# A change to a kernel

A Trainium2 kernel in raw Bass. Each change is traced through the code before it is run; then its result is given, and at the end why.

## The inputs

From the reference program:

~~~python
kernel_name = 'mk_decoder_preln_d1_seqx_r4_ad7e61'
~~~

The reference program's inputs, by name, type and shape:

~~~text
x: float32 [8, 256, 512]
ctx_2048: float32 [8, 256, 512]
L0_attn_Wq: float32 [512, 512]
L0_attn_bq: float32 [512]
L0_attn_Wk: float32 [512, 512]
L0_attn_bk: float32 [512]
L0_attn_Wv: float32 [512, 512]
L0_attn_bv: float32 [512]
L0_attn_Wo: float32 [512, 512]
L0_attn_bo: float32 [512]
L0_xattn_ssm_kernel: float32 [32, 512]
L0_xattn_D: float32 [32]
L0_ffn_Wr: float32 [512, 12]
L0_ffn_br: float32 [12]
L0_ffn_w1: float32 [12, 512, 1280]
L0_ffn_b1: float32 [12, 1280]
L0_ffn_w2: float32 [12, 1280, 512]
L0_ffn_b2: float32 [12, 512]
L0_ffn_Wp1: float32 [512, 256]
L0_ffn_bp1: float32 [256]
L0_ffn_Wp2: float32 [256, 1]
L0_ffn_bp2: float32 [1]
~~~

## The kernel

This version passes the check below. Parts that the changes do not touch are left out, as marked.

~~~python
from contextlib import ExitStack
import concourse.bass as bass
from concourse import mybir
F32 = mybir.dt.float32
F32R = mybir.dt.float32r
I32 = mybir.dt.int32
BF16 = mybir.dt.bfloat16
U32 = mybir.dt.uint32
ACT = mybir.ActivationFunctionType
ALU = mybir.AluOpType
AX_X = mybir.AxisListType.X
P = 128
B, S, D = 8, 256, 512
KD = D // P
TPB = S // P
NT = B * TPB
HEADS = 16
HD = D // HEADS
START, RECENT = 26, 64
NK = START + RECENT
SCALE = float(HD) ** -0.5
EPS = 1e-5
SH = 32
CH = 8
LB = D // P
ND = 5
# ... lines 27 to 32 stand in the diff
E, TOPK = 12, 3
FF = 1280
KF = FF // P
NTILE = NT * TOPK + (E * (P - 1)) // P
PAIRS = NTILE // 2 - 1
TRASH = NT * P
WS = KD * FF + KF * D
WC = 512
NCHUNK = WS // WC
N1 = KD * FF // WC
NSTAGE = 4
NPART = 4
WQ = WS // NPART
PER = NCHUNK // NPART
C_ID = 0
C_UP = C_ID + P
C_ONE = C_UP + P
C_IOTA = C_ONE + P
C_ROPE = C_IOTA + P
C_LOW = C_ROPE + 3 * HD
C_TOK = C_LOW + E * E
C_TRASH = C_TOK + NT
HALVES = 2
BH = B // HALVES
C_GRP = C_TRASH + 1
NCONST = C_GRP + 2 * BH - 1
def view(ap, off, dims):
    return bass.AP(tensor=ap.tensor, offset=ap.offset + off, ap=[ap.ap[0]] + [list(d) for d in dims])
def bc(ap, n):
    return bass.AP(tensor=ap.tensor, offset=ap.offset, ap=[list(d) for d in ap.ap] + [[0, n]])
class Steps:
    def __init__(self, eng, sem, base=0):
        self.eng, self.sem, self.base, self.n = eng, sem, base, 0
    def do(self, ins):
        self.n += 1
        ins.then_inc(self.sem, 1)
        self.eng.wait_ge(self.sem, self.base + self.n)
def attention(nc, xs, cst, x, wqT, wkT, wvT, woT, bq, bk, bv, bo, consts, qe, taps, diag, kpad):
    with ExitStack() as ctx:
        def sb(name, shape, dt=F32):
            return ctx.enter_context(nc.sbuf_tensor(name, shape, dt))
        def psum(name, shape):
            return ctx.enter_context(nc.psum_tensor(name, shape, F32))
        def sem(name):
            return ctx.enter_context(nc.semaphore(name))
        wq, wk, wv, wo = (sb(n, [P, KD * D]) for n in ("wq", "wk", "wv", "wo"))
        bias_q, bias_k, bias_v, bias_o = (sb(n, [P, D]) for n in ("bias_q", "bias_k", "bias_v", "bias_o"))
        stats = sb("stats", [P, NT, 6])
        mv = sb("mv", [P, NT, 2])
        rstd = sb("rstd", [P, NT])
        xn = sb("xn", [P, TPB, D])
        xT = sb("xT", [P, TPB, KD, P])
# ... lines 85 to 103 left out
        power = sb("power", [P, TPB])
# ... lines 105 to 114 left out
        var_ready = sem("var_ready")
        std_ready = sem("std_ready")
        xn_ready = sem("xn_ready")
        xt_done = sem("xt_done")
# ... lines 119 to 132 left out
        dve_step = sem("dve_step")
        pool_step = sem("pool_step")
        stats_done = sem("stats_done")
# ... lines 136 to 162 left out
        block = ctx.enter_context(nc.Block())
        @block.sync
        def _(sp):
            xt = x.rearrange("b (t p) d -> p (b t) d", p=P)
            for i in range(4):
                sp.dma_start(xs[:, 4 * i:4 * i + 4, :], xt[:, 4 * i:4 * i + 4, :]).then_inc(x_in[i], 16)
            for w, src, s in ((wq, wqT, wq_in), (wk, wkT, wk_in), (wv, wvT, wv_in), (wo, woT, wo_in)):
                sp.dma_start(w[:].rearrange("p (k n) -> p k n", k=KD),
                             src.rearrange("(k p) n -> p k n", p=P)).then_inc(s, 16)
            sp.dma_start(dd[:], diag.rearrange("(h a) -> h a", a=1)).then_inc(taps_in, 16)
            sp.wait_ge(pad_zero, 1)
            sp.dma_start(kp[:, P - 1:P - 1 + D], taps).then_inc(taps_in, 16)
            sp.wait_ge(pad_ready, 1)
            sp.dma_start(kpad, kp).then_inc(pad_out, 16)
            sp.wait_ge(pad_out, 16)
        @block.scalar
        def _(act):
            act.dma_start(cst[:], consts).then_inc(c_in, 16)
            for t, src in ((bias_q, bq), (bias_k, bk), (bias_v, bv), (bias_o, bo)):
                act.dma_start(t[:], src.partition_broadcast(P)).then_inc(b_in, 16)
            act.wait_ge(var_ready, 1)
            nc.scalar.activation(rstd[:], rstd[:], ACT.Sqrt).then_inc(std_ready, 1)
# ... lines 185 to 189 left out
            def evac_x(b, t):
                lo, hi, at = ((0, START, 0), (P - RECENT, P, START))[t]
                act.wait_ge(xt_done, 2 * b + t + 1)
                ps = ps_t[:].rearrange("p (k n) -> p k n", k=KD)
                nc.scalar.activation(xkT[:, :, at:at + hi - lo], ps[:, :, lo:hi], ACT.Copy)
                nc.scalar.activation(xT[:, t], ps, ACT.Copy).then_inc(t_evac, 1)
# ... lines 196 to 276 left out
            def inverse_std(b):
                pool.wait_ge(var1_ready, b + 1)
                nc.gpsimd.tensor_tensor(rstd1[:], rstd1[:], power[:], ALU.pow).then_inc(rstd1_ready, 1)
# ... lines 280 to 308 left out
        def _(dve):
# ... lines 310 to 324 left out
            def normalise(b, t):
                if not isinstance(b, int) or b:
                    dve.wait_ge(xt_done, 2 * b + t - 1)
                i = 2 * b + t
                nc.vector.tensor_scalar(xn[:, t], xs[:, i], mv[:, i, 0:1], rstd[:, bass.ds(i, 1)],
                                        ALU.subtract, ALU.mult).then_inc(xn_ready, 1)
# ... lines 331 to 412 left out
            nc.vector.tensor_tensor(kp[:, P - 1:P], kp[:, P - 1:P], dd[:], ALU.add).then_inc(pad_ready, 1)
# ... lines 414 to 427 left out
        def _(pe):
            pe.wait_ge(c_in, 16)
            ident = cst[:, C_ID:C_ID + P]
# ... lines 431 to 436 left out
            def transposes(idx, done, src, rows):
                free_t(idx)
                for k in range(KD):
                    last = nc.tensor.transpose(ps_t[:, k * P:k * P + rows], src[0:rows, k * P:(k + 1) * P],
                                               ident[0:rows, 0:rows])
                last.then_inc(done, 1)
            def x_t(b, t):
                pe.wait_ge(xn_ready, 2 * b + t + 1)
                transposes(t_xt(b, t), xt_done, xn[:, t], P)
# ... lines 446 to 485 left out
            def p_v(b, t):
# ... lines 487 to 490 left out
                for k in range(KD):
                    for g in range(4):
                        head, at = 4 * k + g, (4 * g + k) * P
# ... lines 494 to 496 left out
            def batch(b, late, x_next, last):
# ... lines 498 to 524 left out
                if x_next:
                    x_t(b + 2, 0)
                w_o(b, 1, last)
            x_t(0, 0)
            x_t(0, 1)
            pe.wait_ge(wq_in, 16)
            project(0, 0, bank_qkv0[0])
            project(0, 1, bank_qkv0[1])
            pe.wait_ge(wk_in, 16)
            project(0, 2, bank_qkv0[2])
            pe.wait_ge(wv_in, 16)
            project(0, 3, bank_qkv0[3])
            for j in range(3):
                qk_t(0, j)
            pe.wait_ge(wo_in, 16)
            x_t(1, 0)
            batch(0, False, True, False)
            with pe.Fori(1, B - 2) as b:
                batch(b, True, True, False)
            batch(B - 2, True, False, False)
# ... lines 545 to 829 stand in the diff
        def sb(name, shape, dt=F32):
            return ctx.enter_context(nc.sbuf_tensor(name, shape, dt))
        def psum(name, shape):
            return ctx.enter_context(nc.psum_tensor(name, shape, F32))
        def sem(name):
            return ctx.enter_context(nc.semaphore(name))
        TE = NT * E
        ex = sb("ex", [P, NT, E])
        rank = sb("rank", [P, NT, E])
        sel = sb("sel", [P, NT, E])
        ew = sb("ew", [P, NT, E])
        slot = sb("slot", [P, NT, E])
        before = sb("before", [P, 2, NT + 1, E])
        col = sb("col", [P, 2, NT])
        cnt = sb("cnt", [P, 6, E])
        slot3 = sb("slot3", [P, TOPK, NT])
        slot3_i = sb("slot3_i", [P, 3, TOPK * NT], I32)
# ... lines 847 to 849 left out
        PLACE, TILE = NT * P, NT * NTILE
# ... lines 851 to 853 left out
        ps_c = psum("ps_c", [P, 512])
        ps_m = psum("ps_m", [P, 512])
        ps_r = psum("ps_r2", [P, 1, 512])
        dve_step = sem("dve_step_r")
# ... lines 858 to 864 left out
        def value_hot(k):
            at = 2 * PLACE + (k % 2) * 2 * TILE
            return hot[:, at:at + 2 * TILE]
        block = ctx.enter_context(nc.Block())
        @block.sync
        def _(sp):
            sp.dma_start(b2_sb[:, 0], bass.AP(tensor=b2.tensor, offset=0, ap=[[0, P], [1, D]])).then_inc(b2_in, 16)
            for q in range(NPART):
                sp.dma_start(w_lo[:, 0, q * WQ:(q + 1) * WQ].bitcast(F32), wcat[0, :, q * WQ:(q + 1) * WQ])\
                    .then_inc(w_in[q], 16)
            sp.wait_ge(b2_in, 16)
            for q in range(NPART):
                sp.wait_ge(w_in[q], 16)
        @block.scalar
        def _(act):
            def exp(n):
                act.wait_ge(exp_in, n + 1)
                nc.scalar.activation(ex[:], ex[:], ACT.Exp).then_inc(exp_out, 1)
            def upper(q):
                act.wait_ge(w_in[q], 16)
                nc.scalar.activation(w_hi[:, 0, q * WQ:(q + 1) * WQ], w_lo[:, 0, q * WQ:(q + 1) * WQ].bitcast(F32),
                                     ACT.Copy).then_inc(cast, 1)
            exp(0)
            upper(0)
            exp(1)
            for q in range(1, NPART):
                upper(q)
        @block.tensor
        def _(pe):
# ... lines 894 to 908 left out
        def _(dve):
            v = nc.vector
            steps = Steps(dve, dve_step)
# ... lines 912 to 919 left out
            v.tensor_tensor(ex[:], prob[:], bc(mx, E), ALU.subtract).then_inc(exp_in, 1)
# ... lines 921 to 936 left out
            v.tensor_tensor(ex[:], prob[:], bc(mx, E), ALU.subtract).then_inc(exp_in, 1)
# ... lines 938 to 941 left out
            v.tensor_tensor(ew[:], ex[:], bc(den, E), ALU.mult).then_inc(sel_ready, 1)
# ... lines 943 to 1027 left out
        def sb(name, shape, dt=F32):
            return ctx.enter_context(nc.sbuf_tensor(name, shape, dt))
        def psum(name, shape):
            return ctx.enter_context(nc.psum_tensor(name, shape, F32))
        def sem(name):
            return ctx.enter_context(nc.semaphore(name))
# ... lines 1034 to 1046 left out
        ps_x = psum("ps_xd", [P, 512])
# ... lines 1048 to 1066 left out
        added = sem("added")
        w_rounded = sem("w_rounded")
        block = ctx.enter_context(nc.Block())
# ... lines 1070 to 1187 left out
            def evac_x(i):
                act.wait_ge(x_done, i + 1)
                act.wait_ge(xl_ready, i + 1)
                nc.scalar.activation(xf[:], ps_x[:], ACT.Copy)
                nc.scalar.activation(xh[:], ps_x[:], ACT.Copy).then_inc(xh_ready, 1)
# ... lines 1193 to 1237 left out
            def x_t(i, j, par):
                pe.wait_ge(g_in[par], 16 * j + 16)
                pe.wait_ge(xh_ready, i + 1)
                for k in range(KD):
                    last = nc.tensor.transpose(ps_x[:, k * P:(k + 1) * P], xg[:, par, k * P:(k + 1) * P], ident)
                last.then_inc(x_done, 1)
# ... lines 1244 to 1297 left out
def finish(nc, cst, x2, x2_in, acc, wp1, bp1, wp2, bp2, out):
    PH = wp1.shape[1]
    KP = PH // P
    with ExitStack() as ctx:
        def sb(name, shape, dt=F32):
            return ctx.enter_context(nc.sbuf_tensor(name, shape, dt))
        def psum(name):
            return ctx.enter_context(nc.psum_tensor(name, [P, HALVES, 512], F32))
        def sem(name):
            return ctx.enter_context(nc.semaphore(name))
# ... lines 1308 to 1318 left out
        small_in = sem("small_in_e")
# ... lines 1320 to 1323 left out
        z_done, z_ready, e_ready, step, gated, stored = (
            sem(n) for n in ("z_done", "z_ready", "e_ready", "step_e", "gated", "stored"))
        block = ctx.enter_context(nc.Block())
        @block.sync
        def _(sp):
            src = acc.rearrange("(t p) d -> p t d", p=P)
            for b in range(B):
                sp.dma_start(o[:, TPB * b:TPB * (b + 1)], src[:, TPB * b:TPB * (b + 1)]).then_inc(o_in[b], 16)
            dst = out.rearrange("b (t p) d -> p (b t) d", p=P)
            for b in range(B):
                sp.wait_ge(gated, TPB * (b + 1))
                sp.dma_start(dst[:, TPB * b:TPB * (b + 1)], o[:, TPB * b:TPB * (b + 1)]).then_inc(stored, 16)
            sp.wait_ge(stored, 16 * B)
        @block.scalar
        def _(act):
            act.dma_start(bp1_sb[:], bp1).then_inc(small_in, 16)
            act.dma_start(wp2_sb[:], wp2).then_inc(small_in, 16)
            act.dma_start(bp2_sb[:], bp2.partition_broadcast(P)).then_inc(small_in, 16)
            act.dma_start(wp1_sb[:], wp1.rearrange("(k p) n -> p k n", p=P)).then_inc(small_in, 16)
            for h in range(HALVES):
# ... lines 1344 to 1346 left out
                nc.scalar.activation(pooled[:], ps_pool[0:BH, h], ACT.Copy, scale=1.0 / S).then_inc(pooled_ready, 1)
                act.wait_ge(pt_done, h + 1)
                nc.scalar.activation(pooled_t[:, h], ps_pt[:, h, 0:KD * BH], ACT.Copy).then_inc(pt_ready, 1)
                act.wait_ge(small_in, 64)
                act.wait_ge(hid_done, h + 1)
                for c in range(KP):
                    last = nc.scalar.activation(hid[:, h, c], ps_hid[:, h, c * BH:(c + 1) * BH], ACT.Relu,
                                                bias=bp1_sb[:, c:c + 1])
# ... lines 1355 to 1357 left out
                nc.scalar.activation(zh, zh, ACT.Exp, scale=-1.0).then_inc(e_ready, 1)
        @block.tensor
        def _(pe):
            ident = cst[0:BH, C_ID:C_ID + BH]
            def pool_half(h):
                for b in range(h * BH, (h + 1) * BH):
                    pe.wait_ge(o_in[b], 16)
                    at = C_GRP + BH - 1 - b % BH
# ... lines 1366 to 1369 left out
            def gate_half(h):
# ... lines 1371 to 1374 left out
                pe.wait_ge(small_in, 64)
# ... lines 1376 to 1391 left out
        def _(dve):
            do = Steps(dve, step).do
            dve.wait_ge(small_in, 64)
            nc.vector.tensor_copy(wp2_b[:], bc(wp2_sb[:], P)).then_inc(wide, 1)
            dve.wait_ge(x2_in, 16 * HALVES)
            for h in range(HALVES):
                zh = z[:, h * BH:(h + 1) * BH]
                dve.wait_ge(z_done, h + 1)
                nc.vector.tensor_scalar(zh, ps_z[:, h, 0:BH], bp2_sb[:], None, ALU.add).then_inc(z_ready, 1)
                dve.wait_ge(e_ready, h + 1)
                do(nc.vector.tensor_scalar(zh, zh, 1.0, None, ALU.add))
                do(nc.vector.reciprocal(zh, zh))
                do(nc.vector.tensor_scalar(zh, zh, 0.7, -0.8, ALU.is_gt, ALU.mult))
                do(nc.vector.tensor_scalar(zh, zh, 1.0, None, ALU.add))
                for i in range(h * NT // HALVES, (h + 1) * NT // HALVES):
                    if i % TPB == 0:
                        dve.wait_ge(o_in[i // TPB], 16)
                    b = i // TPB
                    nc.vector.scalar_tensor_tensor(o[:, i], o[:, i], z[:, b:b + 1], x2[:, i],
                                                   ALU.mult, ALU.add).then_inc(gated, 1)
def decoder_layer(nc, out, **a):
    with ExitStack() as ctx:
        def sb(stack, name, shape, dt=F32):
            return stack.enter_context(nc.sbuf_tensor(name, shape, dt))
        cst = sb(ctx, "cst", [P, NCONST])
        tabs = (sb(ctx, "gidx", [P, NTILE], U32), sb(ctx, "sidx", [P, NTILE], U32), sb(ctx, "wt", [P, NTILE]),
                sb(ctx, "eid", [1, NTILE], I32), sb(ctx, "tstart_i", [1, E], I32), sb(ctx, "wexp", [P, E]))
        b1_sb = sb(ctx, "b1_sb", [P, E * KF])
        kpad = nc.dram_tensor("kpad", (SH, KPAD), F32, kind="Internal").ap()
        x2d = nc.dram_tensor("x2d", (NT * P, D), F32, kind="Internal").ap()
        xnd = nc.dram_tensor("xnd", (NT * P, D), F32, kind="Internal").ap()
        acc = nc.dram_tensor("acc", (NT * P + P, D), F32, kind="Internal").ap()
        with ExitStack() as mid:
            prob = sb(mid, "prob", [P, NT, E])
            with ExitStack() as early:
                xs = sb(early, "xs", [P, NT, D])
                qe = sb(early, "qe", [P, LB * B * SH * QE])
                attention(nc, xs, cst, a["x"], a["L0_attn_Wq"], a["L0_attn_Wk"], a["L0_attn_Wv"], a["L0_attn_Wo"],
# ... lines 1430 to 1438 stand in the diff
                x2_in = late.enter_context(nc.semaphore("x2_in"))
                x2 = w_hi[:, 0, 0:NT * D].bitcast(F32).rearrange("p (t d) -> p t d", d=D)
                with ExitStack() as busy:
                    def right(name, shape, dt=F32):
                        return busy.enter_context(nc.sbuf_tensor(name, shape, dt, side="right"))
                    stage = right("stage", [P, NSTAGE, WC])
                    b2_sb = right("b2_sb", [P, 2, D])
                    stage_in = [busy.enter_context(nc.semaphore(f"stage_in{i}")) for i in range(NSTAGE)]
                    split_done = busy.enter_context(nc.semaphore("split_done"))
                    b2_in = busy.enter_context(nc.semaphore("b2_in"))
                    b2_ready = busy.enter_context(nc.semaphore("b2_ready"))
                    route(nc, cst, prob, w_hi, w_lo, split_done, a["wcat"], a["L0_ffn_b2"], b2_sb,
                          b2_in, b2_ready, tabs)
                    experts(nc, cst, w_hi, w_lo, stage, stage_in, split_done, a["wcat"], a["L0_ffn_b2"], b2_sb, b2_in,
                            b2_ready, b1_sb, xnd, x2d, x2, x2_in, acc, tabs)
                finish(nc, cst, x2, x2_in, acc, a["L0_ffn_Wp1"], a["L0_ffn_bp1"], a["L0_ffn_Wp2"], a["L0_ffn_bp2"], out)
def const_table():
    import numpy as np
    c = np.zeros((P, NCONST), np.float32)
    p = np.arange(P)
    c[:, C_ID:C_ID + P] = p[:, None] == p[None]
# ... lines 1460 to 1462 left out
    theta = (np.float32(1.0) / np.float32(10000.0) ** (np.arange(0, HD, 2, dtype=np.float32) / np.float32(HD)))
    key_pos = np.where(p < START, p, S - NK + p)
    for j, pos in enumerate((p, P + p, key_pos)):
        angle = (pos.astype(np.float32)[:, None] * theta[None]).astype(np.float32)
        c[:, C_ROPE + j * HD:C_ROPE + j * HD + HD // 2] = np.cos(angle)
        c[:, C_ROPE + j * HD + HD // 2:C_ROPE + (j + 1) * HD] = np.sin(angle)
# ... lines 1469 to 1500 left out
~~~

## The check

Each version is built for the chip and then run in the instruction-level simulator with its race detector on. The run must end, and the outputs must be finite and agree with the reference within bounds. A version can fail by a data race, a semaphore race, a deadlock, NaN or inf, wrong values, a read of memory that it has not written, or a refusal by the build. The simulator fills memory that was never written with NaN and refuses most reads of bytes that still belong to an earlier tile. The race detector takes semaphore waits and drains, with what follows from them, as order. Queue order serves between TensorE's matmuls and transposes, except in the row-tile case below; on another engine it does not order a compute instruction's write after an earlier compute instruction's read, whatever the distance. It also counts as data races, when nothing orders them, two engines on one PSUM bank and 32-partition quadrant, reads included; two matmuls from different row tiles of one tiling mode into one bank and quadrant; and two Pool instructions in which different Q7 cores both read or both write the same 16 partitions, the cores being counted from each operand's start partition. A wait on an engine's compute instruction covers its earlier compute instructions. Most reads of SBUF or PSUM bytes last written under another tensor's name are refused, padding included.

## Change 1, to the kernel above

~~~diff
--- before.py
+++ after.py
@@ -27,6 +27,12 @@
 CE = CH + ND - 1
 WRAP = CH - ND
 YE = (WRAP + CH) * ND
+NEAR = CH * (ND - 1)
+FAR = CH // 2
+NPAIR = NEAR + FAR
+SPAN = 512 // B
+HALF = SH // 2
+GROUP = 4
 NKV = 4
 QE = 2 * CH
 KPAD = 640
@@ -545,285 +551,371 @@
             batch(B - 1, True, False, True)
             n_t(B - 1, 0)
             n_t(B - 1, 1)
-def convolution(nc, qe, res, ctx_rev, kpad):
+def convolution(nc, xs, cst, qe, res, ctx_rev, kpad, prob, wr, br, b1, b1_sb, x2d, xnd, acc):
     with ExitStack() as ctx:
         def sb(name, shape, dt=F32):
             return ctx.enter_context(nc.sbuf_tensor(name, shape, dt))
-        def psum(name, shape):
-            return ctx.enter_context(nc.psum_tensor(name, shape, F32))
         def sem(name):
             return ctx.enter_context(nc.semaphore(name))
-        NCOL = B * ND * CH
+        NCOL = B * NPAIR
         toe = sb("toe", [P, 2, D])
         cc = sb("cc", [P, 2, LB * B * CE])
         kv = sb("kv", [P, NKV, LB * NCOL])
         ye = sb("ye", [P, 2, LB * B * YE])
         prod = sb("prod", [P, LB * B * CH * CH])
-        ps = psum("ps_b", [P, 8, 512])
+        stats = sb("stats_c", [P, NT, 6])
+        mv = sb("mv_c", [P, NT, 2])
+        rstd = sb("rstd_c", [P, NT])
+        nmr = sb("nmr_c", [P, NT])
+        power = sb("power_c", [P, 1])
+        wr_sb = sb("wr_sb", [P, KD, HD])
+        br_sb = sb("br_sb", [P, E])
+        xn = sb("xn_c", [P, 2, D])
+        xT = sb("xT_c", [P, B, KD * P])
+        added = sb("added_c", [P, D])
+        lT = sb("lT", [P, P])
+        zeros = added
+        ps = ctx.enter_context(nc.psum_tensor("ps_b", [P, 8, 512], F32))
         toe_in = [sem("toe_in0"), sem("toe_in1")]
         cc_in = [sem("cc_in0"), sem("cc_in1")]
         kv_ready = sem("kv_ready")
         conv_done = sem("conv_done")
         ye_ready = sem("ye_ready")
+        bank_free = sem("bank_free")
+        added_ready = sem("added_ready")
         prod_ready = sem("prod_ready")
         res_ready = sem("res_ready")
+        small_in, zeroed, acc_out = sem("small_in"), sem("zeroed"), sem("acc_out")
+        rt_done = sem("rt_done")
+        x2_ready = sem("x2_ready")
+        stats_done, aggr = sem("stats_done_c"), sem("aggr_c")
+        scaled = sem("scaled")
+        rstd_ready, nmr_ready = sem("rstd_ready_c"), sem("nmr_ready_c")
+        xn_ready = sem("xn_ready_c")
+        xt_done = sem("xt_done_c")
+        xt_evac = sem("xt_evac_c")
+        lt_done = sem("lt_done")
+        lt_evac = sem("lt_evac")
+        logit_done = sem("logit_done")
+        logit_read = sem("logit_read")
+        xn_out = [sem("xn_out0"), sem("xn_out1")]
+        x2_out = sem("x2_out")
+        def token_tile(n):
+            return TPB * n if n < B else TPB * (n - B) + 1
+        IN_SUMS, IN_TURNED = 7, 5
+        def gap_view(half):
+            return view(ps[:], half * LB * 512 + NPAIR, [[512, LB], [SPAN, B], [1, P // B]])
+        def gap_slot(half, l):
+            return view(ps[:], (half * LB + l) * 512 + NPAIR, [[SPAN, B], [1, P // B]])
+        def sums_slot(n, l):
+            return gap_slot(0, l) if n < IN_SUMS else ps[:, n % 2, l * P:(l + 1) * P]
+        def turned_slot(n, k):
+            return gap_slot(1, k) if n < IN_TURNED else ps[:, 2 + n % 2, k * P:(k + 1) * P]
+        def split_row(ap):
+            return view(ap, 0, [[P, LB], [P // B, B], [1, P // B]])
+        lt, lg = ps[:, 4], ps[:, 5]
         block = ctx.enter_context(nc.Block())
         @block.sync
         def _(sp):
-            def load_toe(h, par, first):
-                at = h * KPAD
-                if not first:
-                    at, n = sp.snap(at), sp.snap(h + 1)
-                    sp.wait_ge(conv_done, n)
-                sp.dma_start(toe[:, par], bass.AP(tensor=kpad.tensor, offset=at, ap=[[1, P], [1, D]]))\
-                    .then_inc(toe_in[par], 16)
-            def load_cc(h, par, first):
+            def load_toe(h):
+                if h > 1:
+                    sp.wait_ge(conv_done, h - 1)
+                sp.dma_start(toe[:, h % 2], bass.AP(tensor=kpad.tensor, offset=h * KPAD, ap=[[1, P], [1, D]]))\
+                    .then_inc(toe_in[h % 2], 16)
+            def load_cc(h):
+                if h > 1:
+                    sp.wait_ge(kv_ready, h - 1)
                 row = h * (P * LB * B * CE)
-                if not first:
-                    row, n = sp.snap(row), sp.snap(h + 1)
-                    sp.wait_ge(kv_ready, n)
-                sp.dma_start(cc[:, par], bass.AP(tensor=ctx_rev.tensor, offset=row,
-                                                 ap=[[LB * B * CE, P], [1, LB * B * CE]])).then_inc(cc_in[par], 16)
-            load_cc(0, 0, True)
-            load_cc(1, 1, True)
-            load_toe(0, 0, True)
-            load_toe(1, 1, True)
-            sp.wait_ge(kv_ready, 3)
-            load_cc(2, 0, True)
-            with sp.Fori(1, SH // 2 - 1) as i:
-                load_toe(2 * i, 0, False)
-                load_cc(2 * i + 1, 1, False)
-                load_toe(2 * i + 1, 1, False)
-                load_cc(2 * i + 2, 0, False)
-            sp.wait_ge(conv_done, SH - 1)
-            load_toe(SH - 2, 0, True)
-            sp.wait_ge(kv_ready, SH)
-            load_cc(SH - 1, 1, True)
-            sp.wait_ge(conv_done, SH)
-            load_toe(SH - 1, 1, True)
+                sp.dma_start(cc[:, h % 2], bass.AP(tensor=ctx_rev.tensor, offset=row,
+                                                   ap=[[LB * B * CE, P], [1, LB * B * CE]])).then_inc(cc_in[h % 2], 16)
+            def store(n):
+                rows = slice(token_tile(n) * P, (token_tile(n) + 1) * P)
+                sp.wait_ge(x2_ready, n + 1)
+                sp.dma_start(x2d[rows], xs[:, token_tile(n)]).then_inc(x2_out, 16)
+                sp.wait_ge(xn_ready, n + 1)
+                sp.dma_start(xnd[rows], xn[:, n % 2]).then_inc(xn_out[n % 2], 16)
+            load_cc(0)
+            load_cc(1)
+            load_toe(0)
+            load_toe(1)
+            load_cc(2)
+            sp.wait_ge(zeroed, 1)
+            sp.dma_start(wr_sb[:, :, 0:E], wr.rearrange("(k p) e -> p k e", p=P)).then_inc(small_in, 16)
+            sp.dma_start(br_sb[:], br.partition_broadcast(P)).then_inc(small_in, 16)
+            sp.dma_start(b1_sb[:], b1).then_inc(small_in, 16)
+            stored = 0
+            for h in range(2, SH):
+                load_toe(h)
+                if h + 1 < SH:
+                    load_cc(h + 1)
+                if h == HALF + 7 + 2 * stored:
+                    store(stored)
+                    stored += 1
+            for n in range(stored, NT):
+                store(n)
+            sp.wait_ge(x2_out, 16 * NT)
+            sp.wait_ge(xn_out[0], 8 * NT)
+            sp.wait_ge(xn_out[1], 8 * NT)
+            sp.wait_ge(small_in, 48)
         @block.gpsimd
         def _(pool):
-            pool.sem_inc(kv_ready, 2)
-            def multiply(h, buf, free):
-                pool.wait_ge(cc_in[buf % 2], h * 8 + (16 - 8 * (buf % 2)))
-                if free:
-                    pool.wait_ge(prod_ready, h)
-                c = cc[:, buf % 2]
+            def multiply(h):
+                pool.wait_ge(cc_in[h % 2], 16 * (h // 2 + 1))
+                if h > 2:
+                    pool.wait_ge(prod_ready, h - 2)
+                if h >= NKV:
+                    pool.wait_ge(conv_done, h - NKV + 1)
+                buf = h % NKV
+                c = cc[:, h % 2]
                 nc.gpsimd.tensor_tensor(
-                    view(kv[:, buf], 0, [[ND * CH, LB * B], [ND, CH], [1, ND]]),
-                    view(c, 0, [[CE, LB * B], [1, CH], [0, ND]]),
-                    view(c, 0, [[CE, LB * B], [1, CH], [1, ND]]), ALU.mult).then_inc(kv_ready, 1)
-            for h in range(NKV):
-                multiply(h, h, h == NKV - 1)
-            with pool.Fori(1, SH // NKV) as i:
-                for buf in range(NKV):
-                    multiply(NKV * i + buf, buf, True)
+                    view(kv[:, buf], NEAR, [[NPAIR, LB * B], [1, FAR]]),
+                    view(c, 0, [[CE, LB * B], [1, FAR]]),
+                    view(c, FAR, [[CE, LB * B], [1, FAR]]), ALU.mult)
+                nc.gpsimd.tensor_tensor(
+                    view(kv[:, buf], 0, [[NPAIR, LB * B], [ND - 1, CH], [1, ND - 1]]),
+                    view(c, 0, [[CE, LB * B], [1, CH], [0, ND - 1]]),
+                    view(c, 0, [[CE, LB * B], [1, CH], [1, ND - 1]]), ALU.mult).then_inc(kv_ready, 1)
+            def inverse_std(n):
+                pool.wait_ge(aggr, n + 1)
+                r = rstd[:, n:n + 1]
+                nc.gpsimd.tensor_scalar(r, mv[:, n, 1:2], EPS, None, ALU.add).then_inc(scaled, 1)
+                pool.wait_ge(scaled, 2 * n + 1)
+                nc.gpsimd.tensor_tensor(r, r, power[:], ALU.pow).then_inc(rstd_ready, 1)
+                pool.wait_ge(rstd_ready, n + 1)
+                m = nmr[:, n:n + 1]
+                nc.gpsimd.tensor_tensor(m, mv[:, n, 0:1], r, ALU.mult).then_inc(scaled, 1)
+                pool.wait_ge(scaled, 2 * n + 2)
+                nc.gpsimd.tensor_scalar(m, m, -1.0, None, ALU.mult).then_inc(nmr_ready, 1)
+            nc.gpsimd.memset(wr_sb[:], 0.0)
+            nc.gpsimd.memset(power[:], -0.5)
+            nc.gpsimd.memset(zeros[:], 0.0).then_inc(zeroed, 1)
+            pool.wait_ge(zeroed, 1)
+            for h in range(SH):
+                multiply(h)
+                if h == NKV - 1:
+                    pool.dma_start(acc.rearrange("(t p) d -> p t d", p=P), view(zeros[:], 0, [[0, NT + 1], [1, D]]))\
+                        .then_inc(acc_out, 16)
+                n, odd = divmod(h - HALF - 5, 2)
+                if 0 <= n and not odd:
+                    inverse_std(n)
+            for n in range((SH - HALF - 4) // 2, NT):
+                inverse_std(n)
+            pool.wait_ge(acc_out, 16)
         @block.scalar
         def _(act):
-            act.sem_inc(ye_ready, 2)
-            def evacuate(h, par):
-                act.wait_ge(conv_done, h + 3)
-                act.wait_ge(prod_ready, h + 1)
-                for at, src, n in ((0, (CH - WRAP) * ND, WRAP * ND), (WRAP * ND, 0, CH * ND)):
-                    ins = nc.scalar.activation(
-                        view(ye[:, par], at, [[B * YE, LB], [YE, B], [1, n]]),
-                        view(ps[:], 4 * par * 512 + src, [[512, LB], [CH * ND, B], [1, n]]), ACT.Copy)
-                ins.then_inc(ye_ready, 1)
-            with act.Fori(0, SH // 2) as i:
-                evacuate(2 * i, 0)
-                evacuate(2 * i + 1, 1)
+            def evacuate(h):
+                par, near = h % 2, ND - 1
+                act.wait_ge(conv_done, h + 1)
+                if h > 1:
+                    act.wait_ge(prod_ready, h - 1)
+                for at, src, n in ((0, (CH - WRAP) * near, WRAP), (WRAP * ND, 0, CH)):
+                    nc.scalar.activation(
+                        view(ye[:, par], at, [[YE, LB * B], [ND, n], [1, near]]),
+                        view(ps[:], 4 * par * 512 + src, [[SPAN, LB * B], [near, n], [1, near]]), ACT.Copy)
+                nc.scalar.activation(
+                    view(ye[:, par], WRAP * ND + near, [[YE, LB * B], [FAR * ND, 2], [ND, FAR]]),
+                    view(ps[:], 4 * par * 512 + NEAR, [[SPAN, LB * B], [0, 2], [1, FAR]]), ACT.Copy)\
+                    .then_inc(ye_ready, 1)
+            def normalise(n):
+                act.wait_ge(nmr_ready, n + 1)
+                if n > 1:
+                    act.wait_ge(xt_done, n - 1)
+                    act.wait_ge(xn_out[n % 2], 16 * (n // 2))
+                nc.scalar.activation(xn[:, n % 2], xs[:, token_tile(n)], ACT.Identity, bias=nmr[:, n:n + 1],
+                                     scale=rstd[:, n:n + 1]).then_inc(xn_ready, 1)
+            def evac_x(n):
+                act.wait_ge(xt_done, n + 1)
+                if n >= B:
+                    act.wait_ge(lt_done, n // GROUP - 1)
+                if n < IN_TURNED:
+                    ins = nc.scalar.activation(split_row(xT[:, n % B]), gap_view(1), ACT.Copy)
+                else:
+                    ins = nc.scalar.activation(xT[:, n % B], ps[:, 2 + n % 2], ACT.Copy)
+                ins.then_inc(xt_evac, 1)
+                return ins
+            def evac_sums(n):
+                act.wait_ge(rt_done, n + 1)
+                if n:
+                    act.wait_ge(x2_ready, n)
+                else:
+                    act.wait_ge(acc_out, 16)
+                nc.scalar.activation(split_row(added[:]), gap_view(0), ACT.Copy).then_inc(added_ready, 1)
+            def evac_lt(g):
+                act.wait_ge(lt_done, g + 1)
+                if g:
+                    act.wait_ge(logit_done, g)
+                nc.scalar.activation(lT[:], lt[:, 0:P], ACT.Copy).then_inc(lt_evac, 1)
+            for h in range(SH):
+                evacuate(h)
+                n, odd = divmod(h - HALF - 2, 2)
+                if 0 <= n and not odd:
+                    evac_sums(n)
+                m, odd = divmod(h - HALF - 7, 2)
+                if 0 <= m and not odd:
+                    evac_x(m)
+                act.sem_inc(bank_free, 1)
+                n, odd = divmod(h - HALF - 4, 2)
+                if 0 <= n and not odd:
+                    normalise(n)
+            evac_x(5)
+            normalise(6)
+            evac_lt(0)
+            evac_x(6)
+            normalise(7)
+            evac_x(7)
+            normalise(8)
+            evac_lt(1)
+            for n in range(8, 12):
+                normalise(n + 1)
+                evac_x(n)
+            evac_lt(2)
+            for n in range(12, NT):
+                if n + 1 < NT:
+                    normalise(n + 1)
+                evac_x(n)
+            evac_lt(3)
         @block.tensor
         def _(pe):
-            pe.sem_inc(conv_done, 2)
-            def convolve(h, buf):
-                par = buf % 2
-                pe.wait_ge(toe_in[par], h * 8 + (16 - 8 * par))
-                pe.wait_ge(kv_ready, h + 3)
-                pe.wait_ge(ye_ready, h + 1)
+            ident = cst[:, C_ID:C_ID + P]
+            def free_banks(h):
+                if h > 1:
+                    pe.wait_ge(bank_free, h - 1)
+            def convolve(h):
+                par, buf = h % 2, h % NKV
+                pe.wait_ge(toe_in[par], 16 * (h // 2 + 1))
+                pe.wait_ge(kv_ready, h + 1)
+                free_banks(h)
                 for l in range(LB):
                     for m in range(l + 1):
-                        last = nc.tensor.matmul(ps[:, 4 * par + l, 0:NCOL], toe[:, par, (l - m) * P:(l - m + 1) * P],
+                        last = nc.tensor.matmul(view(ps[:], (4 * par + l) * 512, [[SPAN, B], [1, NPAIR]]),
+                                                toe[:, par, (l - m) * P:(l - m + 1) * P],
                                                 kv[:, buf, m * NCOL:(m + 1) * NCOL],
                                                 start=(m == 0), stop=(m == l))
                 last.then_inc(conv_done, 1)
-            with pe.Fori(0, SH // NKV) as i:
-                for buf in range(NKV):
-                    convolve(NKV * i + buf, buf)
+            def sum_t(n):
+                pe.wait_ge(res_ready, HALF if n < B else SH)
+                free_banks(min(HALF + 2 + 2 * n, SH))
+                if n > IN_SUMS + 1:
+                    pe.wait_ge(x2_ready, n - 1)
+                b, t = divmod(token_tile(n), TPB)
+                for l in range(LB):
+                    at = (l * B + b) * S + t * P
+                    last = nc.tensor.transpose(sums_slot(n, l), res[:, at:at + P], ident)
+                last.then_inc(rt_done, 1)
+            def x_t(n):
+                pe.wait_ge(xn_ready, n + 1)
+                free_banks(HALF + 7 + 2 * n if n < IN_TURNED else SH)
+                if n > IN_TURNED + 1:
+                    pe.wait_ge(xt_evac, n - 1)
+                for k in range(KD):
+                    last = nc.tensor.transpose(turned_slot(n, k), xn[:, n % 2, k * P:(k + 1) * P], ident)
+                last.then_inc(xt_done, 1)
+            def logits_t(g):
+                pe.wait_ge(xt_evac, GROUP * (g + 1))
+                pe.wait_ge(small_in, 48)
+                free_banks(SH + 1)
+                if g:
+                    pe.wait_ge(lt_evac, g)
+                for k in range(KD):
+                    for m in range(GROUP):
+                        last = nc.tensor.matmul(lt[m * HD:(m + 1) * HD, 0:P], wr_sb[:, k],
+                                                xT[:, (g % 2) * GROUP + m, k * P:(k + 1) * P],
+                                                start=(k == 0), stop=(k == KD - 1))
+                last.then_inc(lt_done, 1)
+            def logits(g):
+                pe.wait_ge(lt_evac, g + 1)
+                if g:
+                    pe.wait_ge(logit_read, g)
+                nc.tensor.transpose(lg[:, 0:P], lT[:], ident).then_inc(logit_done, 1)
+            for h in range(SH):
+                n, odd = divmod(h - HALF - 2, 2)
+                if 0 <= n and not odd:
+                    sum_t(n)
+                n, odd = divmod(h - HALF - 7, 2)
+                if 0 <= n and not odd:
+                    x_t(n)
+                convolve(h)
+            sum_t(7)
+            x_t(5)
+            logits_t(0)
+            x_t(6)
+            logits(0)
+            sum_t(8)
+            x_t(7)
+            sum_t(9)
+            logits_t(1)
+            sum_t(10)
+            logits(1)
+            for n in range(8, 12):
+                x_t(n)
+                sum_t(n + 3)
+            logits_t(2)
+            x_t(12)
+            sum_t(15)
+            logits(2)
+            for n in range(13, NT):
+                x_t(n)
+            logits_t(3)
+            logits(3)
         @block.vector
         def _(dve):
-            dve.sem_inc(prod_ready, 2)
-            def contract(h, par):
-                dve.wait_ge(ye_ready, h + 3)
+            v = nc.vector
+            def contract(h):
+                par = h % 2
+                dve.wait_ge(ye_ready, h + 1)
                 q = qe[:]
                 y = ye[:, par]
                 o = prod[:]
                 lb_q, lb_y, lb_o = [SH * QE, LB * B], [YE, LB * B], [CH * CH, LB * B]
-                nc.vector.tensor_tensor(view(o, 0, [lb_o, [CH, CH], [1, ND]]),
-                                        view(y, WRAP * ND, [lb_y, [ND, CH], [1, ND]]),
-                                        view(q, h * QE, [lb_q, [1, CH], [1, ND]]), ALU.mult)
-                nc.vector.tensor_tensor(view(o, ND, [lb_o, [CH, CH], [1, WRAP]]),
-                                        view(y, WRAP, [lb_y, [ND, CH], [ND - 1, WRAP]]),
-                                        view(q, h * QE + CH - WRAP, [lb_q, [1, CH], [1, WRAP]]), ALU.mult)\
+                v.tensor_tensor(view(o, 0, [lb_o, [CH, CH], [1, ND]]),
+                                view(y, WRAP * ND, [lb_y, [ND, CH], [1, ND]]),
+                                view(q, h * QE, [lb_q, [1, CH], [1, ND]]), ALU.mult)
+                v.tensor_tensor(view(o, ND, [lb_o, [CH, CH], [1, WRAP]]),
+                                view(y, WRAP, [lb_y, [ND, CH], [ND - 1, WRAP]]),
+                                view(q, h * QE + CH - WRAP, [lb_q, [1, CH], [1, WRAP]]), ALU.mult)\
                     .then_inc(prod_ready, 1)
-                dve.wait_ge(prod_ready, h + 3)
-                nc.vector.tensor_reduce(view(res[:], h * CH, [[S, LB * B], [1, CH]]),
-                                        view(o, 0, [lb_o, [CH, CH], [1, CH]]), AX_X, ALU.add).then_inc(res_ready, 1)
+                dve.wait_ge(prod_ready, h + 1)
+                v.tensor_reduce(view(res[:], h * CH, [[S, LB * B], [1, CH]]),
+                                view(o, 0, [lb_o, [CH, CH], [1, CH]]), AX_X, ALU.add).then_inc(res_ready, 1)
                 dve.wait_ge(res_ready, h + 1)
-            with dve.Fori(0, SH // 2) as i:
-                contract(2 * i, 0)
-                contract(2 * i + 1, 1)
+            def add_conv(n):
+                x2 = xs[:, token_tile(n)]
+                if n < IN_SUMS:
+                    dve.wait_ge(added_ready, n + 1)
+                    v.tensor_tensor(x2, x2, added[:], ALU.add).then_inc(x2_ready, 1)
+                else:
+                    dve.wait_ge(rt_done, n + 1)
+                    v.tensor_tensor(x2, x2, ps[:, n % 2], ALU.add).then_inc(x2_ready, 1)
+                dve.wait_ge(x2_ready, n + 1)
+                v.bn_stats(stats[:, n], x2).then_inc(stats_done, 1)
+                dve.wait_ge(stats_done, n + 1)
+                v.bn_aggr(mv[:, n], stats[:, n]).then_inc(aggr, 1)
+            def take_logits(g):
+                dve.wait_ge(logit_done, g + 1)
+                first = token_tile(GROUP * g)
+                v.tensor_tensor(view(prob[:], first * E, [[TPB * E, GROUP], [1, E]]),
+                                view(lg, 0, [[HD, GROUP], [1, E]]),
+                                view(br_sb[:], 0, [[0, GROUP], [1, E]]), ALU.add).then_inc(logit_read, 1)
+            for h in range(SH):
+                contract(h)
+                n, odd = divmod(h - HALF - 2, 2)
+                if 0 <= n and not odd:
+                    add_conv(n)
+            for n in range(7, 10):
+                add_conv(n)
+            take_logits(0)
+            for n in range(10, 13):
+                add_conv(n)
+            take_logits(1)
+            for n in range(13, NT):
+                add_conv(n)
+            take_logits(2)
+            take_logits(3)
+            dve.wait_ge(logit_read, NT // GROUP)
 def q_tile(qe, b, t, at):
     return view(qe[:], b * (SH * QE) + t * (SH // 2) * QE + at, [[B * SH * QE, LB], [QE, SH // 2], [1, CH]])
 def ps_tile(ps):
     return view(ps[:], 0, [[P, LB], [CH, SH // 2], [1, CH]])
-def logits_phase(nc, xs, cst, res, prob, wr, br, b1, b1_sb, x2d, xnd, acc):
-    with ExitStack() as ctx:
-        def sb(name, shape, dt=F32):
-            return ctx.enter_context(nc.sbuf_tensor(name, shape, dt))
-        def psum(name, shape):
-            return ctx.enter_context(nc.psum_tensor(name, shape, F32))
-        def sem(name):
-            return ctx.enter_context(nc.semaphore(name))
-        stats = sb("stats_c", [P, NT, 6])
-        mv = sb("mv_c", [P, NT, 2])
-        rstd = sb("rstd_c", [P, NT])
-        wr_sb = sb("wr_sb", [P, KD * E])
-        br_sb = sb("br_sb", [P, E])
-        xn = sb("xn_c", [P, TPB, D])
-        xT = sb("xT_c", [P, TPB, KD * P])
-        zeros = sb("zeros", [P, D])
-        ps_r = psum("ps_r", [P, 2, 512])
-        ps_x = psum("ps_x", [P, 2, 512])
-        ps_l = psum("ps_l", [P, 2, 512])
-        small_in, zeroed, acc_out = sem("small_in"), sem("zeroed"), sem("acc_out")
-        rt_done = sem("rt_done")
-        x2_ready = sem("x2_ready")
-        aggr = sem("aggr_c")
-        var_ready, std_ready = sem("var_ready_c"), sem("std_ready_c")
-        dve_step = sem("dve_step_c")
-        xn_ready = sem("xn_ready_c")
-        xt_done = sem("xt_done_c")
-        xt_evac = sem("xt_evac_c")
-        logit_done = sem("logit_done")
-        logit_read = sem("logit_read")
-        xn_out = [sem("xn_out0"), sem("xn_out1")]
-        x2_out = sem("x2_out")
-        block = ctx.enter_context(nc.Block())
-        @block.sync
-        def _(sp):
-            sp.dma_start(wr_sb[:].rearrange("p (k e) -> p k e", k=KD), wr.rearrange("(k p) e -> p k e", p=P))\
-                .then_inc(small_in, 16)
-            sp.dma_start(br_sb[:], br.partition_broadcast(P)).then_inc(small_in, 16)
-            sp.dma_start(b1_sb[:], b1).then_inc(small_in, 16)
-            def store(b, t, dram, src, ready, out):
-                at = sp.snap((2 * b + t) * (P * D))
-                n = sp.snap(2 * b + t + 1)
-                sp.wait_ge(ready, n)
-                sp.dma_start(bass.AP(tensor=dram.tensor, offset=at, ap=[[D, P], [1, D]]), src)\
-                    .then_inc(out, 16)
-            x2t = x2d.rearrange("(t p) d -> p t d", p=P)
-            for i in range(4):
-                sp.wait_ge(x2_ready, 4 * i + 4)
-                sp.dma_start(x2t[:, 4 * i:4 * i + 4], xs[:, 4 * i:4 * i + 4]).then_inc(x2_out, 16)
-            with sp.Fori(0, B) as b:
-                for t in range(TPB):
-                    store(b, t, xnd, xn[:, t], xn_ready, xn_out[t])
-            sp.wait_ge(x2_out, 16 * 4)
-            sp.wait_ge(xn_out[0], 16 * B)
-            sp.wait_ge(xn_out[1], 16 * B)
-            sp.wait_ge(small_in, 48)
-        @block.gpsimd
-        def _(pool):
-            nc.gpsimd.memset(zeros[:], 0.0).then_inc(zeroed, 1)
-            pool.wait_ge(zeroed, 1)
-            pool.dma_start(acc.rearrange("(t p) d -> p t d", p=P), view(zeros[:], 0, [[0, NT + 1], [1, D]]))\
-                .then_inc(acc_out, 16)
-            pool.wait_ge(acc_out, 16)
-        @block.scalar
-        def _(act):
-            act.sem_inc(xt_evac, 2)
-            act.wait_ge(var_ready, 1)
-            nc.scalar.activation(rstd[:], rstd[:], ACT.Sqrt).then_inc(std_ready, 1)
-            def evacuate(b, t):
-                act.wait_ge(xt_done, 2 * b + t + 1)
-                act.wait_ge(logit_done, 2 * b + t + 1)
-                nc.scalar.activation(xT[:, t], ps_x[:, t], ACT.Copy).then_inc(xt_evac, 1)
-            with act.Fori(0, B) as b:
-                evacuate(b, 0)
-                evacuate(b, 1)
-        @block.tensor
-        def _(pe):
-            ident = cst[:, C_ID:C_ID + P]
-            pe.sem_inc(logit_done, 2)
-            for i in range(NT):
-                if i > 1:
-                    pe.wait_ge(x2_ready, i - 1)
-                for l in range(LB):
-                    at = (l * B + i // TPB) * S + i % TPB * P
-                    last = nc.tensor.transpose(ps_r[:, i % 2, l * P:(l + 1) * P], res[:, at:at + P], ident)
-                last.then_inc(rt_done, 1)
-            pe.wait_ge(small_in, 48)
-            def transposes(b, t):
-                pe.wait_ge(xn_ready, 2 * b + t + 1)
-                pe.wait_ge(xt_evac, 2 * b + t + 1)
-                for k in range(KD):
-                    last = nc.tensor.transpose(ps_x[:, t, k * P:(k + 1) * P], xn[:, t, k * P:(k + 1) * P], ident)
-                last.then_inc(xt_done, 1)
-            def logits(b, t):
-                pe.wait_ge(xt_evac, 2 * b + t + 3)
-                pe.wait_ge(logit_read, 2 * b + t + 1)
-                for k in range(KD):
-                    last = nc.tensor.matmul(ps_l[:, t, 0:E], xT[:, t, k * P:(k + 1) * P],
-                                            wr_sb[:, k * E:(k + 1) * E], start=(k == 0), stop=(k == KD - 1))
-                last.then_inc(logit_done, 1)
-            with pe.Fori(0, B) as b:
-                transposes(b, 0)
-                transposes(b, 1)
-                logits(b, 0)
-                logits(b, 1)
-        @block.vector
-        def _(dve):
-            dve.sem_inc(logit_read, 2)
-            v = nc.vector
-            steps = Steps(dve, dve_step)
-            do = steps.do
-            def add_conv(b, t):
-                i = 2 * b + t
-                dve.wait_ge(rt_done, i + 1)
-                v.tensor_tensor(xs[:, i], xs[:, i], ps_r[:, t], ALU.add).then_inc(x2_ready, 1)
-                dve.wait_ge(x2_ready, i + 1)
-                v.bn_stats(stats[:, i], xs[:, i]).then_inc(aggr, 1)
-            with dve.Fori(0, B) as b:
-                add_conv(b, 0)
-                add_conv(b, 1)
-            dve.wait_ge(aggr, NT)
-            for t in range(NT):
-                v.bn_aggr(mv[:, t], stats[:, t]).then_inc(aggr, 1)
-            dve.wait_ge(aggr, 2 * NT)
-            v.tensor_scalar(rstd[:], mv[:, :, 1], EPS, None, ALU.add).then_inc(var_ready, 1)
-            dve.wait_ge(std_ready, 1)
-            do(v.reciprocal(rstd[:], rstd[:]))
-            def normalise(b, t, first):
-                if not first:
-                    dve.wait_ge(xt_done, 2 * b + t - 1)
-                    dve.wait_ge(xn_out[t], 16 * b)
-                i = 2 * b + t
-                v.tensor_scalar(xn[:, t], xs[:, i], mv[:, i, 0:1], rstd[:, bass.ds(i, 1)],
-                                ALU.subtract, ALU.mult).then_inc(xn_ready, 1)
-            def take_logits(b, t):
-                dve.wait_ge(logit_done, 2 * b + t + 3)
-                v.tensor_tensor(prob[:, 2 * b + t], ps_l[:, t, 0:E], br_sb[:], ALU.add).then_inc(logit_read, 1)
-            normalise(0, 0, True)
-            normalise(0, 1, True)
-            dve.wait_ge(small_in, 48)
-            with dve.Fori(0, B - 1) as b:
-                normalise(b + 1, 0, False)
-                normalise(b + 1, 1, False)
-                take_logits(b, 0)
-                take_logits(b, 1)
-            take_logits(B - 1, 0)
-            take_logits(B - 1, 1)
-            dve.wait_ge(logit_read, NT + 2)
 def route(nc, cst, prob, w_hi, w_lo, split_done, wcat, b2, b2_sb, b2_in, b2_ready, tabs):
     gidx, sidx, wt, eid, tstart_i, wexp = tabs
     with ExitStack() as ctx:
@@ -1430,9 +1522,8 @@
                           a["L0_attn_bq"], a["L0_attn_bk"], a["L0_attn_bv"], a["L0_attn_bo"], a["consts"], qe,
                           a["L0_xattn_ssm_kernel"], a["L0_xattn_D"], kpad)
                 res = sb(early, "res", [P, LB * B * S])
-                convolution(nc, qe, res, a["ctx_rev"], kpad)
-                logits_phase(nc, xs, cst, res, prob, a["L0_ffn_Wr"], a["L0_ffn_br"], a["L0_ffn_b1"], b1_sb,
-                             x2d, xnd, acc)
+                convolution(nc, xs, cst, qe, res, a["ctx_rev"], kpad, prob, a["L0_ffn_Wr"], a["L0_ffn_br"],
+                            a["L0_ffn_b1"], b1_sb, x2d, xnd, acc)
             with ExitStack() as late:
                 w_hi = late.enter_context(nc.sbuf_tensor("w_hi", [P, 2, WS], F32R, side="right"))
                 w_lo = late.enter_context(nc.sbuf_tensor("w_lo", [P, 2, WS], F32R, side="right"))
~~~

### Trace

1. Hunks in order.
 - Constants: NEAR=32, FAR=4, NPAIR=36, SPAN=64, HALF=16, GROUP=4.
 - `convolution` absorbs `logits_phase`. It uses one tensor `ps_b` over 8 banks, new buffers (`xn`, `xT`, `added`, `lT`, padded `wr_sb`, `nmr`) and new semaphores (`bank_free`, `added_ready`, `scaled` and others).
 - The loops are unrolled, the bias increments go, and `kv` shrinks from 40 to 36 columns per batch.
 - Routing transposes go into unused columns of the convolution banks. Logits are computed transposed, four tiles at a time.
 - The caller makes one call in place of two.

2. Pair algebra. Is anything lost by dropping four of eight far pairs? CE=12, so c[j+8] repeats c[j], and row i≥4 of column 4 is c[i]·c[i-4], which is FAR pair i-4. ACT's far copy uses `[0, 2]` to write it twice. The first three `ye` rows never receive column 4. DVE's wrap read is `view(y, WRAP, [lb_y, [ND, CH], [ND - 1, WRAP]])`, offsets 3, 7, 11 plus 5i, which are columns 3, 2, 1 only. The main read starts at row 3, where all five columns are written. No NaN enters.

3. PSUM geometry. A batch span is 64 columns: 0–35 convolution, 36–51 gap. The last gap column is 7·64+51=499, below 512. A moving operand of 288 columns lands in 8×36. A later `start` on the same bank clears bits, not data (the Trainium skill's PSUM page), so the transposed gap values survive `convolve(h)`.

4. Space, in bytes per partition. xs+qe+res is 131072. toe 4096, cc 3072, kv 18432, ye 14080, prod 8192, xn 4096, xT 16384, added 2048, lT 512, wr_sb 512 and about 740 of small tensors bring it to about 203240. The outer constants, tables, b1 and prob add about 5392, giving about 208630 against about 212800. It fits by about 4 KiB.

5. Input buffers. `load_cc(h)` waits `kv_ready` ≥ h-1, so multiply(h-2) has read that parity. `load_toe(h)` waits `conv_done` ≥ h-1. multiply(h) waits `conv_done` ≥ h-3, so conv(h-4) has left buf h%4. The last trip is h=31: cc_in[1] ≥ 256 and conv_done ≥ 28. `added` doubles as `zeros`, and evac_sums(0) waits `acc_out`. `small_in` is waited only at its total, 48. These close.

6. Can ye or prod be overwritten early? evacuate(h) waits `prod_ready` ≥ h-1, so contract(h-2) has multiplied. contract(h) follows `wait_ge(res_ready, h)` from the trip before. Closed.

7. Bank reuse, the new mechanism. PE: `free_banks(h)` is `pe.wait_ge(bank_free, h - 1)`. ACT's trip is evacuate(h), the optional evac_sums or evac_x, then `act.sem_inc(bank_free, 1)`. For h=2 PE waits `bank_free` ≥ 1, raised after evacuate(0), and then rewrites banks 0–3. Does that increment mean the ACT reads have completed? It is attached to no activation. The last activation of evacuate increments `ye_ready`, which PE no longer waits on. The skill's PSUM page says semaphore operations are sequencer instructions, that the sequencer waits only for earlier engine instructions to be dispatched, and that an increment on such a trailing instruction is not a completion signal.

8. Does another chain order evacuate(0) before convolve(2)? convolve(2) waits `toe_in[0]` ≥ 32, from load_toe(2) after `conv_done` ≥ 1; that concerns PE only. It waits `kv_ready` ≥ 3; multiply(2) has no `prod_ready` wait because h is not above 2. Nothing names evacuate(0). Middle trip, convolve(20): `kv_ready` ≥ 21, where multiply(20) waits `prod_ready` ≥ 18, i.e. contract(17) and through it evacuate(17). The reads of par 0 at stake are evacuate(18) and evac_sums(0). Not covered. At h=18 ACT's own `rt_done` wait precedes evac_sums(0) and says nothing of its end.

9. Could ACT itself have waited before the increment? In trip 0, after `evacuate(h)` no wait stands between the final copy's `.then_inc(ye_ready, 1)` and the `sem_inc`. In trip 23, evac_x(0)'s increment is `xt_evac`, again not waited by ACT. Only if the raised semaphore counts as covering ACT's earlier work does the order hold; the skill's page says it does not.

10. Remaining places: the pipeline for deadlock. sum_t(n) is at h=18+2n for n=0..6, x_t(n) at 23+2n for n=0..4, normalise(n) at 20+2n for n=0..5, inverse_std(n) after multiply(21+2n). normalise(0) needs multiply(21): prod_ready ≥ 19, i.e. evacuate(18), already issued. store(n) at SP h=23+2n waits for normalise(n) of ACT trip 20+2n, which does not need the later loads. It progresses.

11. Tail. PE sum_t(7), x_t(5), logits_t(0), x_t(6), logits(0) meet ACT evac_x(5), normalise(6), evac_lt(0) in a compatible order. sum_t(9) waits x2_ready ≥ 8. take_logits(0) stands after add_conv(9), before logits(1) needs logit_read ≥ 1. logits_t(2) needs xt_evac ≥ 12; ACT's normalise(12) before evac_x(11) needs add_conv(12), whose sum_t(12) was issued earlier on PE. logits(2) needs logit_read ≥ 2, fed by take_logits(1) after add 12. No cycle.

12. Column tiles. `lt[m * HD:(m + 1) * HD, 0:P]` puts four groups in four quadrants of bank 4 at K=128, so one row tile; `start` clears per quadrant. xT slot n%8 is rewritten at n=8 after lt_done ≥ 1. Padded columns of `wr_sb` are zeroed before the DMA, which waits `zeroed`. The prob offsets for g=0..3 are tiles 0, 8, 1, 9 with step 2, matching token_tile.

13. Weighing. Values, counts, space and progress close. The riskiest access is PE's rewriting of banks 0–3 in convolve(2) against ACT's reads in evacuate(0), ordered only by a bare `act.sem_inc`. It would recur in every later trip, on one bank and quadrant. The forecast is a data race between ACT reads and TensorE writes, with the reservation that the check may take the bare increment as covering ACT's earlier instructions, in which case the version would pass.

Verdict before the run: it fails with a data race (chance of passing: 42 in 100).

### Result

The version failed with a data race.

~~~text
PsumBankConflict: PSUM bank conflict (core 0): PE WRITE(ps_b) and the earlier Activation READ(ps_b) both use PSUM bank 0, partitions 0-31, and nothing orders them: the earlier instruction is Activation instruction #377 and engine PE is only synchronized with Activation instructions through #374.
Prior Instruction I-2447 : ACT Activation out=[dt.float32@ye_set+19:[[3520, 128], [55, 32], [5, 8]]] in=[dt.float32@ps_b_set+32:[[4096, 128], [64, 32], [0, 2], [1, 4]], 0, 1, 0] func=ActivationFunctionType.Copy  update:S[ye_ready]++1
Current Instruction I-2795 :  PE Matmult wait:S[bank_free]>=1 out=[dt.float32@ps_b_set:[[4096, 128], [64, 8], [1, 36]]] in=[dt.float32@kv_set+2304:[[4608, 128], [1, 288]], dt.float32@toe_set:[[1024, 128], [1, 128]]] start_tensor_calc=True stop_tensor_calc=True tile_size=(128, 128) tile_position=(0, 0) 
~~~

## Trying a fix

Step 7 found it: `I-2795`, `convolve(2)`'s first matmul after `bank_free` ≥ 1, meets `I-2447`, `evacuate(0)`'s far copy, Activation #377, while PE is synchronized only through #374. PE should wait on the activations' own `ye_ready`, `added_ready` and `xt_evac`, as completions carry order.

~~~diff
--- before.py
+++ after.py
@@ -582,5 +582,4 @@
         conv_done = sem("conv_done")
         ye_ready = sem("ye_ready")
-        bank_free = sem("bank_free")
         added_ready = sem("added_ready")
         prod_ready = sem("prod_ready")
@@ -754,5 +753,4 @@
                 if 0 <= m and not odd:
                     evac_x(m)
-                act.sem_inc(bank_free, 1)
                 n, odd = divmod(h - HALF - 4, 2)
                 if 0 <= n and not odd:
@@ -780,5 +778,9 @@
             def free_banks(h):
                 if h > 1:
-                    pe.wait_ge(bank_free, h - 1)
+                    pe.wait_ge(ye_ready, h - 1)
+                if h > HALF + 3:
+                    pe.wait_ge(added_ready, (h - HALF - 2) // 2)
+                if h > HALF + 8:
+                    pe.wait_ge(xt_evac, (h - HALF - 7) // 2)
             def convolve(h):
                 par, buf = h % 2, h % NKV
~~~

The three waits name the last bank reads of every ACT trip through h-2. At h=33 they ask 32, 7 and 5, which ACT reaches within its main loop, so no new deadlock is expected. The gap reads stay covered: sums at trips 18 to 30, turned tiles at 23 to 31. No memory is added. The remaining risk is a fault hidden behind the first, in the tail, the left-out lines or the tight SBUF total; passing is more likely. Chance of passing: 77 in 100.

The patched version passed the check.

The run confirms that completion waits remove the reported conflict and that nothing behind it fails the check; the patched version was not run on a chip. The patch cures the fault: PE now waits on the copies that read the banks. It gives up only the separate counter `bank_free`; the gap transposes and unrolled loops stay. The waits on `added_ready` and `xt_evac` were not tested alone. No other `sem_inc` is left in the printed lines of `convolution`.

## Why change 1 failed

The rule that decides is the Trainium skill's PSUM page: a separate semaphore operation shows that earlier engine instructions were dispatched, while an increment carried by the engine instruction fires on its completion.

Before the change `convolve(h)` had `pe.wait_ge(ye_ready, h + 1)` with the count started at 2, so it waited for the last copy of `evacuate(h-2)` itself.

A chip is exposed too: by the same page, a TensorE write meeting a ScalarE read in one bank and quadrant raises `PSUM_COLLISION`, and the reader mostly gets wrong data. Whether the two overlap in time on a given run was not tested.

The trace in hindsight. Steps 7 to 9 decided it, and they hold; the pair that step 13 forecast is the reported one.

Step 13's reservation, that the check might take a bare increment as covering ACT's earlier work, was a guess that the failing run settles against. The closures of space and progress in steps 4, 10 and 11 are supported by the patched version, which adds no memory and passes with the same tail order.

To carry over. When a change releases memory that an engine has read or written, check what carries the increment. It should be the last accessing instruction, a later instruction of that engine whose completion covers it, or a drain. A separate semaphore instruction serves only if the engine has waited for that access, or drained, first.
